# A change to a kernel

A Trainium2 kernel in Tile. Each change is traced through the code before it is run; then its result is given, and at the end why.

## The inputs

From the reference program:

~~~python
kernel_name = 'mk_flamingo_gated_d2_seqx_r8_8509d0'
~~~

The reference program's inputs, by name, type and shape:

~~~text
x: float32 [4, 512, 128]
ctx_1024: float32 [4, 77, 128]
itok_BxS_8_8191: int32 [4, 512]
itok_BxS2_1_8191: int32 [4, 77]
mask_BxSxS2_if1: int32 [4, 512, 77]
g_xattn: float32 [2]
g_ffn: float32 [2]
L0_xattn_Wq: float32 [128, 128]
L0_xattn_Wk: float32 [128, 128]
L0_xattn_Wv: float32 [128, 128]
L0_xattn_Wo: float32 [128, 128]
L0_xattn_bo: float32 [128]
L0_ffn_w_router: float32 [128, 8]
L0_ffn_w1: float32 [8, 128, 512]
L0_ffn_b1: float32 [8, 512]
L0_ffn_w2: float32 [8, 512, 128]
L0_ffn_b2: float32 [8, 128]
L1_xattn_W_q: float32 [128, 128]
L1_xattn_W_k: float32 [128, 128]
L1_xattn_W_v: float32 [128, 128]
L1_xattn_W_o: float32 [128, 128]
L1_ffn_gate_w: float32 [8, 128]
L1_ffn_w1: float32 [512, 8, 128]
L1_ffn_b1: float32 [8, 512]
L1_ffn_w2: float32 [128, 8, 512]
L1_ffn_b2: float32 [8, 128]
~~~

## The kernel

This version passes the check below.

~~~python
from contextlib import ExitStack
import concourse.bass as bass
import concourse.tile as tile
from concourse import mybir
from concourse._compat import with_exitstack
from concourse.masks import make_identity
F32 = mybir.dt.float32
I32 = mybir.dt.int32
AF = mybir.ActivationFunctionType
ALU = mybir.AluOpType
AX = mybir.AxisListType
P = 128
B, S, D = 4, 512, 128
KV = 77
H, HD = 16, 8
NT = S // P
E, F = 8, 512
NC = F // P
HB = 4
EPS = 1e-5
MASKED = -3e38
INV_SQRT_HD = 1.0 / (HD ** 0.5)
SLOPES = [(2.0 ** (-8.0 / H)) ** i for i in range(1, H + 1)]
@with_exitstack
def flamingo_kernel(ctx: ExitStack, tc: tile.TileContext, a: dict, out: bass.AP):
    nc = tc.nc
    PSUM = bass.MemoryType.PSUM
    const = ctx.enter_context(tc.tile_pool(name="const", bufs=1))
    wpool = ctx.enter_context(tc.tile_pool(name="weights", bufs=1))
    kvp = ctx.enter_context(tc.tile_pool(name="kv", bufs=2))
    big = ctx.enter_context(tc.tile_pool(name="big", bufs=2))
    act = ctx.enter_context(tc.tile_pool(name="act", bufs=2))
    small = ctx.enter_context(tc.tile_pool(name="small", bufs=2))
    ps_sc = ctx.enter_context(tc.tile_pool(name="ps_sc", bufs=2, space=PSUM))
    ps_mm = ctx.enter_context(tc.tile_pool(name="ps_mm", bufs=2, space=PSUM))
    ps_acc = ctx.enter_context(tc.tile_pool(name="ps_acc", bufs=2, space=PSUM))
    def psmm():
        return ps_mm.tile([P, 512], F32, tag="mm", name="mm")
    def psacc():
        return ps_acc.tile([P, 512], F32, tag="acc", name="acc")
    ident = const.tile([P, P], F32, tag="ident", name="ident")
    make_identity(nc, ident)
    hmask = const.tile([P, H], F32, tag="hmask", name="hmask")
    nc.vector.tensor_reduce(hmask, ident.rearrange("p (h d) -> p h d", d=HD), AX.X, ALU.add)
    hsel_ps = psmm()
    nc.tensor.transpose(hsel_ps[:H, :P], hmask, ident)
    hsel = const.tile([H, P], F32, tag="hsel", name="hsel")
    nc.vector.tensor_copy(hsel, hsel_ps[:H, :P])
    esel = const.tile([E, E, P], F32, tag="esel", name="esel")
    nc.vector.tensor_copy(esel, ident[:E, :E].unsqueeze(2).to_broadcast([E, E, P]))
    ones_row = const.tile([1, P], F32, tag="ones_row", name="ones_row")
    nc.vector.memset(ones_row, 1.0)
    mhalf = const.tile([P, NT], F32, tag="mhalf", name="mhalf")
    nc.gpsimd.memset(mhalf, -0.5)
    rank = const.tile([P, E], F32, tag="rank", name="rank")
    for e in range(E):
        nc.gpsimd.memset(rank[:, e : e + 1], float(E - e))
    slopes = const.tile([P, H], F32, tag="slopes", name="slopes")
    for h in range(H):
        nc.gpsimd.memset(slopes[:, h : h + 1], SLOPES[h])
    def load(name, shape, src, dtype=F32, pool=wpool, eng=None):
        t = pool.tile(shape, dtype, tag=name, name=name)
        (eng or nc.sync).dma_start(out=t, in_=src)
        return t
    x_sb = []
    for b in range(B):
        x_sb.append(wpool.tile([P, NT, D], F32, tag=f"x{b}", name=f"x{b}"))
    def load_x(b):
        nc.sync.dma_start(out=x_sb[b], in_=a["x"][b].rearrange("(t p) d -> p t d", p=P))
    load_x(0)
    ctxT = load("ctxT", [P, B * KV], a["ctxT"])
    W = []
    for l in range(2):
        W.append({n: load(f"{n}{l}", [D, D], a[f"{n}{l}"], eng=nc.scalar) for n in ("wq", "wk", "wv", "wo")})
        W[l]["router"] = load(f"router{l}", [D, E], a[f"router{l}"], eng=nc.scalar)
        W[l]["b1"] = load(f"b1_{l}", [P, E, NC], a[f"b1_{l}"], eng=nc.scalar)
        W[l]["b2"] = load(f"b2_{l}", [P, E], a[f"b2_{l}"], eng=nc.scalar)
    bo = load("bo", [1, D], a["bo"], eng=nc.scalar)
    gates = wpool.tile([P, 4], F32, tag="gates", name="gates")
    nc.scalar.dma_start(out=gates[:, 0:2], in_=a["g_xattn"].partition_broadcast(P))
    nc.scalar.dma_start(out=gates[:, 2:4], in_=a["g_ffn"].partition_broadcast(P))
    qpos_i = load("qpos_i", [P, B * NT], a["qpos"], dtype=I32, eng=nc.scalar)
    kpos_i = wpool.tile([P, B * KV], I32, tag="kpos_i", name="kpos_i")
    nc.scalar.dma_start(out=kpos_i, in_=a["kpos"].partition_broadcast(P))
    for l in range(2):
        W[l]["w1"] = []
        W[l]["w2"] = []
        for e in range(E):
            if l == 0 and e in (1, 3, 5):
                load_x((e + 1) // 2)
            W[l]["w1"].append(load(f"w1_{l}_{e}", [D, F], a[f"w1_{l}"][e]))
            W[l]["w2"].append(load(f"w2_{l}_{e}", [P, NC, D], a[f"w2_{l}"][e].rearrange("(c p) d -> p c d", p=P)))
    nc.scalar.activation(gates, gates, AF.Tanh)
    qpos = const.tile([P, B * NT], F32, tag="qpos", name="qpos")
    nc.vector.tensor_copy(qpos, qpos_i)
    kpos = const.tile([P, B * KV], F32, tag="kpos", name="kpos")
    nc.vector.tensor_copy(kpos, kpos_i)
    kT = []
    for l in range(2):
        ps = psmm()
        nc.tensor.matmul(ps[:, : B * KV], lhsT=W[l]["wk"], rhs=ctxT, start=True, stop=True)
        t = const.tile([P, B, KV], F32, tag=f"kT{l}", name=f"kT{l}")
        nc.scalar.copy(t.rearrange("p b k -> p (b k)"), ps[:, : B * KV])
        kT.append(t)
    def keys_values(l, b):
        kb = kvp.tile([P, H, KV], F32, tag="kb", name="kb")
        nc.gpsimd.tensor_tensor(
            kb,
            kT[l][:, b, :].unsqueeze(1).to_broadcast([P, H, KV]),
            hmask.unsqueeze(2).to_broadcast([P, H, KV]),
            ALU.mult,
        )
        ps = psmm()
        nc.tensor.matmul(ps[:KV, :D], lhsT=ctxT[:, b * KV : (b + 1) * KV], rhs=W[l]["wv"], start=True, stop=True)
        vb = kvp.tile([KV, HB, HB, 32], F32, tag="vb", name="vb")
        nc.gpsimd.memset(vb, 0.0)
        v4 = ps[:KV, :D].rearrange("k (g j d) -> k g j d", g=HB, j=HB)
        for j in range(HB):
            nc.vector.tensor_copy(vb[:, :, j, j * HD : (j + 1) * HD], v4[:, :, j, :])
        return kb, vb
    def norm_transposed(b):
        x = x_sb[b]
        mv = small.tile([P, NT, 2], F32, tag="mv", name="mv")
        for t in range(NT):
            st = small.tile([P, 6], F32, tag="st", name="st")
            nc.vector.bn_stats(st, x[:, t, :])
            nc.vector.bn_aggr(mv[:, t, :], st)
        rstd = small.tile([P, NT], F32, tag="rstd", name="rstd")
        nc.vector.tensor_scalar(rstd, mv[:, :, 1], EPS, None, ALU.add)
        nc.gpsimd.tensor_tensor(rstd, rstd, mhalf, ALU.pow)
        xn = act.tile([P, NT, D], F32, tag="xn", name="xn")
        ps = psmm()
        for t in range(NT):
            nc.vector.tensor_scalar(
                xn[:, t, :], x[:, t, :], mv[:, t, 0:1], rstd[:, t : t + 1], ALU.subtract, ALU.mult
            )
            nc.tensor.transpose(ps[:, t * P : (t + 1) * P], xn[:, t, :], ident)
        xnT = act.tile([P, S], F32, tag="xnT", name="xnT")
        nc.vector.tensor_copy(xnT, ps)
        return xnT
    class Attention:
        def __init__(self, l, b):
            self.l, self.b = l, b
        def project(self):
            l, b = self.l, self.b
            self.kb, self.vb = keys_values(l, b)
            if l == 1:
                msk = small.tile([P, NT, KV], I32, tag="msk", name="msk")
                nc.sync.dma_start(out=msk, in_=a["mask"][b].rearrange("(t p) k -> p t k", p=P))
                nd = small.tile([P, NT, KV], F32, tag="nd", name="nd")
                for t in range(NT):
                    nc.vector.tensor_scalar(
                        nd[:, t, :], kpos[:, b * KV : (b + 1) * KV], qpos[:, b * NT + t : b * NT + t + 1], None,
                        ALU.subtract,
                    )
                self.nd = small.tile([P, NT, KV], F32, tag="ndm", name="ndm")
                nc.gpsimd.memset(self.nd, MASKED)
                nc.vector.copy_predicated(self.nd, msk, nd)
            xnT = norm_transposed(b)
            ps = psmm()
            nc.tensor.matmul(ps, lhsT=W[l]["wq"], rhs=xnT, start=True, stop=True)
            self.qT = act.tile([P, S], F32, tag="qT", name="qT")
            nc.vector.tensor_scalar(self.qT, ps, INV_SQRT_HD, None, ALU.mult)
            self.s = [None] * NT
            self.den = small.tile([P, NT, H], F32, tag="den", name="den")
        def scores(self, t):
            s = big.tile([P, H, KV], F32, tag="s", name="s", bufs=5)
            self.s[t] = s
            if self.l == 1:
                bias = big.tile([P, H, KV], F32, tag="bias", name="bias", bufs=2)
                nc.gpsimd.tensor_tensor(
                    bias,
                    self.nd[:, t, :].unsqueeze(1).to_broadcast([P, H, KV]),
                    slopes.unsqueeze(2).to_broadcast([P, H, KV]),
                    ALU.mult,
                )
            for half in range(2):
                ps = ps_sc.tile([P, 2, 512], F32, tag="sc", name="sc")
                for g in range(2):
                    h0 = half * 8 + g * HB
                    nc.tensor.matmul(
                        ps[:, g, : HB * KV],
                        lhsT=self.qT[:, t * P : (t + 1) * P],
                        rhs=self.kb[:, h0 : h0 + HB, :].rearrange("p h k -> p (h k)"),
                        start=True,
                        stop=True,
                    )
                hs = slice(half * 8, half * 8 + 8)
                view = ps[:, :, : HB * KV].rearrange("p g (h k) -> p g h k", k=KV)
                s4 = s[:, hs, :].rearrange("p (g h) k -> p g h k", g=2)
                mx = small.tile([P, 2, HB], F32, tag="mx", name="mx", bufs=4)
                mxb = mx.unsqueeze(3).to_broadcast([P, 2, HB, KV])
                if self.l == 0:
                    nc.vector.tensor_reduce(mx, view, AX.X, ALU.max)
                    nc.vector.tensor_tensor(s4, view, mxb, ALU.subtract)
                else:
                    nc.vector.tensor_tensor(
                        s4, view, bias[:, hs, :].rearrange("p (g h) k -> p g h k", g=2), ALU.add
                    )
                    nc.vector.tensor_reduce(mx, s4, AX.X, ALU.max)
                    nc.gpsimd.tensor_tensor(s4, s4, mxb, ALU.subtract)
        def exps(self):
            for t in range(NT):
                flat = self.s[t].rearrange("p h k -> p (h k)")
                nc.scalar.activation(flat, flat, AF.Exp)
            for t in range(NT):
                nc.vector.tensor_reduce(self.den[:, t, :], self.s[t], AX.X, ALU.add)
            den = self.den.rearrange("p t h -> p (t h)")
            if self.l == 1:
                nc.vector.tensor_scalar(den, den, 1.0, None, ALU.add)
            nc.vector.reciprocal(den, den)
            self.o_ps = psacc()
        def values(self, n):
            g, j = n % HB, n // HB
            h = g * HB + j
            ps = psmm()
            for t in range(NT):
                nc.tensor.transpose(ps[:KV, t * P : (t + 1) * P], self.s[t][:, h, :], ident)
            eT = act.tile([KV, S], F32, tag="eT", name="eT", bufs=4)
            if n % 2:
                nc.vector.tensor_copy(eT, ps[:KV, :])
            else:
                nc.scalar.copy(eT, ps[:KV, :])
            nc.tensor.matmul(
                self.o_ps[g * 32 : (g + 1) * 32, :], lhsT=self.vb[:, g, j, :], rhs=eT, start=(j == 0), stop=(j == HB - 1)
            )
        def finish(self):
            l, x = self.l, x_sb[self.b]
            ps = psmm()
            for t in range(NT):
                nc.tensor.transpose(ps[:H, t * P : (t + 1) * P], self.den[:, t, :], ident)
            rT = small.tile([H, S], F32, tag="rT", name="rT")
            nc.scalar.copy(rT, ps[:H, :])
            ps = psmm()
            nc.tensor.matmul(ps, lhsT=hsel, rhs=rT, start=True, stop=True)
            rb = act.tile([P, S], F32, tag="rb", name="rb", bufs=1)
            nc.scalar.copy(rb, ps)
            oT = act.tile([P, S], F32, tag="oT", name="oT", bufs=1)
            nc.vector.tensor_tensor(oT, self.o_ps, rb, ALU.mult)
            ps = psmm()
            for t in range(NT):
                ts = slice(t * P, (t + 1) * P)
                nc.tensor.matmul(ps[:, ts], lhsT=oT[:, ts], rhs=W[l]["wo"], start=True, stop=(l == 1))
                if l == 0:
                    nc.tensor.matmul(ps[:, ts], lhsT=ones_row, rhs=bo, start=False, stop=True)
            xf = x.rearrange("p t d -> p (t d)")
            nc.vector.scalar_tensor_tensor(xf, ps, gates[:, l : l + 1], xf, ALU.mult, ALU.add)
    class Experts:
        def __init__(self, l, b):
            self.l, self.b = l, b
        def route(self):
            l = self.l
            self.xnT = norm_transposed(self.b)
            ps = psmm()
            lg = ps[:, : NT * E].rearrange("p (t e) -> p t e", e=E)
            for t in range(NT):
                nc.tensor.matmul(
                    lg[:, t, :], lhsT=self.xnT[:, t * P : (t + 1) * P], rhs=W[l]["router"], start=True, stop=True
                )
            def sm(name, shape=(P, NT, E)):
                return small.tile(list(shape), F32, tag=name, name=name, bufs=1)
            def wide(v):
                return v.unsqueeze(2).to_broadcast([P, NT, E])
            rank_b = rank.unsqueeze(1).to_broadcast([P, NT, E])
            p = sm("prob")
            r1 = sm("r1", (P, NT))
            nc.vector.tensor_reduce(r1, lg, AX.X, ALU.max)
            nc.vector.tensor_tensor(p, lg, wide(r1), ALU.subtract)
            nc.scalar.activation(p, p, AF.Exp)
            r2 = sm("r2", (P, NT))
            nc.vector.tensor_reduce(r2, p, AX.X, ALU.add)
            nc.vector.reciprocal(r2, r2)
            nc.vector.tensor_tensor(p, p, wide(r2), ALU.mult)
            def first(q, n):
                m = sm(f"m{n}", (P, NT))
                nc.vector.tensor_reduce(m, q, AX.X, ALU.max)
                s = sm(f"s{n}")
                nc.vector.tensor_tensor(s, q, wide(m), ALU.is_equal)
                nc.vector.tensor_tensor(s, s, rank_b, ALU.mult)
                c = sm(f"c{n}", (P, NT))
                nc.vector.tensor_reduce(c, s, AX.X, ALU.max)
                o = sm(f"o{n}")
                nc.vector.tensor_tensor(o, s, wide(c), ALU.is_equal)
                return o
            o1 = first(p, 1)
            q = sm("q")
            nc.vector.scalar_tensor_tensor(q, o1, -2.0, p, ALU.mult, ALU.add)
            o2 = first(q, 2)
            w = sm("w")
            nc.vector.tensor_tensor(w, o1, o2, ALU.add)
            nc.vector.tensor_tensor(w, w, p, ALU.mult)
            ps = psmm()
            for t in range(NT):
                nc.tensor.transpose(ps[:E, t * P : (t + 1) * P], w[:, t, :], ident)
            self.wT = small.tile([E, S], F32, tag="wT", name="wT")
            nc.vector.tensor_copy(self.wT, ps[:E, :])
            self.h = {}
            self.accT = act.tile([P, S], F32, tag="accT", name="accT")
        def up(self, e):
            l = self.l
            h = act.tile([P, NC, S], F32, tag="h", name="h", bufs=2)
            self.h[e] = h
            for c in range(NC):
                ps = psmm()
                nc.tensor.matmul(ps, lhsT=W[l]["w1"][e][:, c * P : (c + 1) * P], rhs=self.xnT, start=True, stop=True)
                nc.scalar.activation(h[:, c, :], ps, AF.Gelu_apprx_tanh, bias=W[l]["b1"][:, e, c : c + 1])
        def down(self, e):
            l = self.l
            ps = psmm()
            nc.tensor.matmul(ps, lhsT=esel[:, e, :], rhs=self.wT, start=True, stop=True)
            wb = act.tile([P, S], F32, tag="wb", name="wb")
            nc.scalar.copy(wb, ps)
            h = self.h.pop(e)
            y = psacc()
            for c in range(NC):
                nc.tensor.matmul(y, lhsT=W[l]["w2"][e][:, c, :], rhs=h[:, c, :], start=(c == 0), stop=(c == NC - 1))
            pr = self.accT if e == 0 else act.tile([P, S], F32, tag="pr", name="pr")
            nc.vector.scalar_tensor_tensor(pr, y, W[l]["b2"][:, e : e + 1], wb, ALU.add, ALU.mult)
            if e:
                nc.gpsimd.tensor_tensor(self.accT, self.accT, pr, ALU.add)
        def finish(self):
            l, x = self.l, x_sb[self.b]
            ps = psmm()
            for t in range(NT):
                ts = slice(t * P, (t + 1) * P)
                nc.tensor.transpose(ps[:, ts], self.accT[:, ts], ident)
            xf = x.rearrange("p t d -> p (t d)")
            nc.vector.scalar_tensor_tensor(xf, ps, gates[:, 2 + l : 3 + l], xf, ALU.mult, ALU.add)
            if l == 1:
                nc.sync.dma_start(out=out[self.b].rearrange("(t p) d -> p t d", p=P), in_=x)
    steps = [(l, b) for l in range(2) for b in range(B)]
    def attention_parts(at):
        return [
            [at.project],
            [lambda: at.scores(0), lambda: at.scores(1)],
            [lambda: at.scores(2), lambda: at.scores(3)],
            [at.exps],
            [lambda n=n: at.values(n) for n in range(0, 6)],
            [lambda n=n: at.values(n) for n in range(6, 12)],
            [lambda n=n: at.values(n) for n in range(12, 16)],
            [at.finish],
        ]
    parts = attention_parts(Attention(*steps[0]))
    for part in parts:
        for f in part:
            f()
    ex = Experts(*steps[0])
    ex.route()
    for i, step in enumerate(steps):
        parts = attention_parts(Attention(*steps[i + 1])) if i + 1 < len(steps) else [[]] * E
        ex.up(0)
        for e in range(E):
            for f in parts[e]:
                f()
            if e + 1 < E:
                ex.up(e + 1)
            ex.down(e)
        done = ex
        if i + 1 < len(steps):
            ex = Experts(*steps[i + 1])
            ex.route()
        done.finish()
_OUT = ((B, S, D), "float32")
def _laid_out(i):
    import numpy as np
    def c(v):
        return np.ascontiguousarray(v)
    i = {k: np.asarray(v) for k, v in i.items()}
    a = {
        "x": c(i["x"]),
        "ctxT": c(i["ctx_1024"].reshape(B * KV, D).T),
        "qpos": c(i["itok_BxS_8_8191"].reshape(B * NT, P).T),
        "kpos": c(i["itok_BxS2_1_8191"].reshape(B * KV)),
        "mask": c(i["mask_BxSxS2_if1"]),
        "g_xattn": c(i["g_xattn"]),
        "g_ffn": c(i["g_ffn"]),
        "bo": c(i["L0_xattn_bo"].reshape(1, D)),
        "router0": c(i["L0_ffn_w_router"]),
        "router1": c(i["L1_ffn_gate_w"].T),
        "w1_0": c(i["L0_ffn_w1"]),
        "w2_0": c(i["L0_ffn_w2"]),
        "w1_1": c(i["L1_ffn_w1"].transpose(1, 2, 0)),
        "w2_1": c(i["L1_ffn_w2"].transpose(1, 2, 0)),
    }
    for l, names in enumerate((("Wq", "Wk", "Wv", "Wo"), ("W_q", "W_k", "W_v", "W_o"))):
        for n, m in zip(("wq", "wk", "wv", "wo"), names):
            a[f"{n}{l}"] = c(i[f"L{l}_xattn_{m}"].T)
        a[f"b1_{l}"] = c(i[f"L{l}_ffn_b1"].reshape(E, NC, P).transpose(2, 0, 1))
        a[f"b2_{l}"] = c(i[f"L{l}_ffn_b2"].T)
    return a
def kernel(**inputs):
    import concourse.bacc as bacc
    from concourse.bass_utils import run_bass_kernel_spmd
    nc = bacc.Bacc("TRN2", target_bir_lowering=False, num_devices=1)
    arrays, args = {}, {}
    for name, v in _laid_out(inputs).items():
        arrays[f"in_{name}"] = v
        args[name] = nc.dram_tensor(f"in_{name}", v.shape, mybir.dt.from_np(v.dtype), kind="ExternalInput").ap()
    out = nc.dram_tensor("out_0", _OUT[0], F32, kind="ExternalOutput").ap()
    with tile.TileContext(nc) as tc:
        flamingo_kernel(tc, args, out)
    r = run_bass_kernel_spmd(nc, [arrays], core_ids=[0])
    return r.results[0]["out_0"]
~~~

## The check

Each version is built for the chip and then run in the instruction-level simulator with its race detector on. The run must end, and the outputs must be finite and agree with the reference within bounds. A version can fail by a data race, a semaphore race, a deadlock, NaN or inf, wrong values, a read of memory that it has not written, or a refusal by the build. The simulator fills memory that was never written with NaN and refuses most reads of bytes that still belong to an earlier tile. Tile gives a tile its slot at its first write; tiles of one tag take their slots in the order in which the code first writes them, while other ready work may be reordered; a deadlock over slots is found when the kernel is built. The race detector takes semaphore waits and drains, with what follows from them, as order. Queue order serves between TensorE's matmuls and transposes, except in the row-tile case below; on another engine it does not order a compute instruction's write after an earlier compute instruction's read, whatever the distance. It also counts as data races, when nothing orders them, two engines on one PSUM bank and 32-partition quadrant, reads included; two matmuls from different row tiles of one tiling mode into one bank and quadrant; and two Pool instructions in which different Q7 cores both read or both write the same 16 partitions, the cores being counted from each operand's start partition. A wait on an engine's compute instruction covers its earlier compute instructions. Most reads of SBUF or PSUM bytes last written under another tensor's name are refused, padding included.

## Change 1, to the kernel above

~~~diff
--- before.py
+++ after.py
@@ -21,6 +21,14 @@
 MASKED = -3e38
 INV_SQRT_HD = 1.0 / (HD ** 0.5)
 SLOPES = [(2.0 ** (-8.0 / H)) ** i for i in range(1, H + 1)]
+CAP = B * S
+REGION = 4096
+UNUSED = CAP
+NFULL, NTAIL = 15, 9
+NBLK = NFULL + NTAIL
+W2_AT, B1_AT, B2_AT = F, 2 * F, 2 * F + NC
+WROW = 2 * F + NC + D
+BIG = 1000.0
 @with_exitstack
 def flamingo_kernel(ctx: ExitStack, tc: tile.TileContext, a: dict, out: bass.AP):
     nc = tc.nc
@@ -31,9 +39,13 @@
     big = ctx.enter_context(tc.tile_pool(name="big", bufs=2))
     act = ctx.enter_context(tc.tile_pool(name="act", bufs=2))
     small = ctx.enter_context(tc.tile_pool(name="small", bufs=2))
+    blk = ctx.enter_context(tc.tile_pool(name="blk", bufs=2))
+    dram = ctx.enter_context(tc.tile_pool(name="dram", bufs=1, space=bass.MemoryType.DRAM))
     ps_sc = ctx.enter_context(tc.tile_pool(name="ps_sc", bufs=2, space=PSUM))
     ps_mm = ctx.enter_context(tc.tile_pool(name="ps_mm", bufs=2, space=PSUM))
     ps_acc = ctx.enter_context(tc.tile_pool(name="ps_acc", bufs=2, space=PSUM))
+    def pssc():
+        return ps_sc.tile([P, 2, 512], F32, tag="sc", name="sc")
     def psmm():
         return ps_mm.tile([P, 512], F32, tag="mm", name="mm")
     def psacc():
@@ -46,8 +58,6 @@
     nc.tensor.transpose(hsel_ps[:H, :P], hmask, ident)
     hsel = const.tile([H, P], F32, tag="hsel", name="hsel")
     nc.vector.tensor_copy(hsel, hsel_ps[:H, :P])
-    esel = const.tile([E, E, P], F32, tag="esel", name="esel")
-    nc.vector.tensor_copy(esel, ident[:E, :E].unsqueeze(2).to_broadcast([E, E, P]))
     ones_row = const.tile([1, P], F32, tag="ones_row", name="ones_row")
     nc.vector.memset(ones_row, 1.0)
     mhalf = const.tile([P, NT], F32, tag="mhalf", name="mhalf")
@@ -58,6 +68,58 @@
     slopes = const.tile([P, H], F32, tag="slopes", name="slopes")
     for h in range(H):
         nc.gpsimd.memset(slopes[:, h : h + 1], SLOPES[h])
+    ones = const.tile([P, P], F32, tag="ones", name="ones")
+    nc.vector.memset(ones, 1.0)
+    upper = const.tile([P, P], F32, tag="upper", name="upper")
+    nc.gpsimd.affine_select(
+        upper, ones, pattern=[[1, P]], compare_op=ALU.is_gt, fill=0.0, base=0, channel_multiplier=-1
+    )
+    region = const.tile([P, E], F32, tag="region", name="region")
+    below = const.tile([P, E, E], F32, tag="below", name="below")
+    nc.gpsimd.memset(below, 0.0)
+    for e in range(E):
+        nc.gpsimd.memset(region[:, e : e + 1], float(REGION * e))
+        if e:
+            nc.gpsimd.memset(below[:, e, :e], 1.0)
+    def counted(name, shape, pattern, base=0, channel_multiplier=0):
+        t = const.tile(shape, F32, tag=name, name=name)
+        nc.gpsimd.iota(
+            t, pattern=pattern, base=base, channel_multiplier=channel_multiplier,
+            allow_small_or_imprecise_dtypes=True,
+        )
+        return t
+    mark = counted("mark", [P, 16], [[P, 16]])
+    nth = counted("nth", [P, E, 8], [[0, E], [1, 8]])
+    block_no = counted("block_no", [P, 1], [[0, 1]], channel_multiplier=1)
+    row_of = counted("row_of", [P, E, 8], [[REGION, E], [256, 8]], base=-UNUSED)
+    odd_i = const.tile([P, 1], I32, tag="odd_i", name="odd_i")
+    nc.gpsimd.iota(odd_i, pattern=[[0, 1]], base=NFULL, channel_multiplier=1)
+    nc.vector.tensor_scalar(odd_i, odd_i, 1, None, ALU.bitwise_and)
+    second = const.tile([P, 1], F32, tag="second", name="second")
+    nc.vector.tensor_copy(second, odd_i)
+    half_no = const.tile([P, 1], F32, tag="half_no", name="half_no")
+    nc.vector.tensor_tensor(half_no, block_no, second, ALU.subtract)
+    nc.vector.tensor_scalar(half_no, half_no, -0.5, 0.5 * NFULL, ALU.mult, ALU.add)
+    late = const.tile([P, 1], F32, tag="late", name="late")
+    nc.vector.tensor_scalar(late, block_no, float(NFULL), None, ALU.is_ge)
+    full_no = const.tile([P, 1], F32, tag="full_no", name="full_no")
+    nc.vector.tensor_tensor(full_no, half_no, late, ALU.mult)
+    nc.vector.tensor_tensor(full_no, full_no, block_no, ALU.add)
+    nc.vector.tensor_tensor(second, second, late, ALU.mult)
+    nc.vector.tensor_scalar(second, second, float(P), None, ALU.mult)
+    full_row = const.tile([P, E * 8], F32, tag="full_row", name="full_row")
+    nc.vector.tensor_scalar(full_row, row_of.rearrange("p e i -> p (e i)"), second, None, ALU.add)
+    xg = dram.tile([E * REGION, D], F32, tag="xg", name="xg")
+    yg = dram.tile([E * REGION, D], F32, tag="yg", name="yg")
+    zero = const.tile([P, CAP], F32, tag="zero", name="zero")
+    nc.gpsimd.memset(zero, 0.0)
+    for e in range(E):
+        nc.gpsimd.dma_start(
+            out=xg[e * REGION : e * REGION + CAP, :].rearrange("(p r) d -> p (r d)", p=P), in_=zero
+        )
+    nc.gpsimd.dma_start(
+        out=xg[UNUSED : UNUSED + 256, :].rearrange("(p r) d -> p (r d)", p=P), in_=zero[:, : 2 * D]
+    )
     def load(name, shape, src, dtype=F32, pool=wpool, eng=None):
         t = pool.tile(shape, dtype, tag=name, name=name)
         (eng or nc.sync).dma_start(out=t, in_=src)
@@ -73,8 +135,6 @@
     for l in range(2):
         W.append({n: load(f"{n}{l}", [D, D], a[f"{n}{l}"], eng=nc.scalar) for n in ("wq", "wk", "wv", "wo")})
         W[l]["router"] = load(f"router{l}", [D, E], a[f"router{l}"], eng=nc.scalar)
-        W[l]["b1"] = load(f"b1_{l}", [P, E, NC], a[f"b1_{l}"], eng=nc.scalar)
-        W[l]["b2"] = load(f"b2_{l}", [P, E], a[f"b2_{l}"], eng=nc.scalar)
     bo = load("bo", [1, D], a["bo"], eng=nc.scalar)
     gates = wpool.tile([P, 4], F32, tag="gates", name="gates")
     nc.scalar.dma_start(out=gates[:, 0:2], in_=a["g_xattn"].partition_broadcast(P))
@@ -82,14 +142,8 @@
     qpos_i = load("qpos_i", [P, B * NT], a["qpos"], dtype=I32, eng=nc.scalar)
     kpos_i = wpool.tile([P, B * KV], I32, tag="kpos_i", name="kpos_i")
     nc.scalar.dma_start(out=kpos_i, in_=a["kpos"].partition_broadcast(P))
-    for l in range(2):
-        W[l]["w1"] = []
-        W[l]["w2"] = []
-        for e in range(E):
-            if l == 0 and e in (1, 3, 5):
-                load_x((e + 1) // 2)
-            W[l]["w1"].append(load(f"w1_{l}_{e}", [D, F], a[f"w1_{l}"][e]))
-            W[l]["w2"].append(load(f"w2_{l}_{e}", [P, NC, D], a[f"w2_{l}"][e].rearrange("(c p) d -> p c d", p=P)))
+    for b in range(1, B):
+        load_x(b)
     nc.scalar.activation(gates, gates, AF.Tanh)
     qpos = const.tile([P, B * NT], F32, tag="qpos", name="qpos")
     nc.vector.tensor_copy(qpos, qpos_i)
@@ -137,7 +191,7 @@
             nc.tensor.transpose(ps[:, t * P : (t + 1) * P], xn[:, t, :], ident)
         xnT = act.tile([P, S], F32, tag="xnT", name="xnT")
         nc.vector.tensor_copy(xnT, ps)
-        return xnT
+        return xn, xnT
     class Attention:
         def __init__(self, l, b):
             self.l, self.b = l, b
@@ -156,7 +210,7 @@
                 self.nd = small.tile([P, NT, KV], F32, tag="ndm", name="ndm")
                 nc.gpsimd.memset(self.nd, MASKED)
                 nc.vector.copy_predicated(self.nd, msk, nd)
-            xnT = norm_transposed(b)
+            _, xnT = norm_transposed(b)
             ps = psmm()
             nc.tensor.matmul(ps, lhsT=W[l]["wq"], rhs=xnT, start=True, stop=True)
             self.qT = act.tile([P, S], F32, tag="qT", name="qT")
@@ -164,7 +218,7 @@
             self.s = [None] * NT
             self.den = small.tile([P, NT, H], F32, tag="den", name="den")
         def scores(self, t):
-            s = big.tile([P, H, KV], F32, tag="s", name="s", bufs=5)
+            s = big.tile([P, H, KV], F32, tag="s", name="s", bufs=8)
             self.s[t] = s
             if self.l == 1:
                 bias = big.tile([P, H, KV], F32, tag="bias", name="bias", bufs=2)
@@ -175,7 +229,7 @@
                     ALU.mult,
                 )
             for half in range(2):
-                ps = ps_sc.tile([P, 2, 512], F32, tag="sc", name="sc")
+                ps = pssc()
                 for g in range(2):
                     h0 = half * 8 + g * HB
                     nc.tensor.matmul(
@@ -210,20 +264,23 @@
                 nc.vector.tensor_scalar(den, den, 1.0, None, ALU.add)
             nc.vector.reciprocal(den, den)
             self.o_ps = psacc()
-        def values(self, n):
-            g, j = n % HB, n // HB
-            h = g * HB + j
-            ps = psmm()
-            for t in range(NT):
-                nc.tensor.transpose(ps[:KV, t * P : (t + 1) * P], self.s[t][:, h, :], ident)
-            eT = act.tile([KV, S], F32, tag="eT", name="eT", bufs=4)
-            if n % 2:
-                nc.vector.tensor_copy(eT, ps[:KV, :])
-            else:
-                nc.scalar.copy(eT, ps[:KV, :])
-            nc.tensor.matmul(
-                self.o_ps[g * 32 : (g + 1) * 32, :], lhsT=self.vb[:, g, j, :], rhs=eT, start=(j == 0), stop=(j == HB - 1)
-            )
+        def values(self, j):
+            eTs = []
+            for g in range(HB):
+                ps = psmm()
+                for t in range(NT):
+                    nc.tensor.transpose(ps[:KV, t * P : (t + 1) * P], self.s[t][:, g * HB + j, :], ident)
+                eT = act.tile([KV, S], F32, tag="eT", name="eT", bufs=8)
+                if g % 2:
+                    nc.vector.tensor_copy(eT, ps[:KV, :])
+                else:
+                    nc.scalar.copy(eT, ps[:KV, :])
+                eTs.append(eT)
+            for g in range(HB):
+                nc.tensor.matmul(
+                    self.o_ps[g * 32 : (g + 1) * 32, :], lhsT=self.vb[:, g, j, :], rhs=eTs[g],
+                    start=(j == 0), stop=(j == HB - 1),
+                )
         def finish(self):
             l, x = self.l, x_sb[self.b]
             ps = psmm()
@@ -245,20 +302,23 @@
                     nc.tensor.matmul(ps[:, ts], lhsT=ones_row, rhs=bo, start=False, stop=True)
             xf = x.rearrange("p t d -> p (t d)")
             nc.vector.scalar_tensor_tensor(xf, ps, gates[:, l : l + 1], xf, ALU.mult, ALU.add)
-    class Experts:
-        def __init__(self, l, b):
-            self.l, self.b = l, b
-        def route(self):
+    class Routing:
+        def __init__(self, l):
+            self.l = l
+            self.rows, self.gw = [], []
+            self.carry = None
+            self.scatters = []
+        def batch(self, b):
             l = self.l
-            self.xnT = norm_transposed(self.b)
+            xn, xnT = norm_transposed(b)
             ps = psmm()
             lg = ps[:, : NT * E].rearrange("p (t e) -> p t e", e=E)
             for t in range(NT):
                 nc.tensor.matmul(
-                    lg[:, t, :], lhsT=self.xnT[:, t * P : (t + 1) * P], rhs=W[l]["router"], start=True, stop=True
+                    lg[:, t, :], lhsT=xnT[:, t * P : (t + 1) * P], rhs=W[l]["router"], start=True, stop=True
                 )
             def sm(name, shape=(P, NT, E)):
-                return small.tile(list(shape), F32, tag=name, name=name, bufs=1)
+                return small.tile(list(shape), F32, tag=name, name=name, bufs=2)
             def wide(v):
                 return v.unsqueeze(2).to_broadcast([P, NT, E])
             rank_b = rank.unsqueeze(1).to_broadcast([P, NT, E])
@@ -271,95 +331,228 @@
             nc.vector.tensor_reduce(r2, p, AX.X, ALU.add)
             nc.vector.reciprocal(r2, r2)
             nc.vector.tensor_tensor(p, p, wide(r2), ALU.mult)
+            gw = const.tile([P, 2, NT], F32, tag=f"gw{l}_{b}", name="gw")
+            pick = sm("pick", (P, 2, NT, E))
             def first(q, n):
-                m = sm(f"m{n}", (P, NT))
+                m = gw[:, n, :]
                 nc.vector.tensor_reduce(m, q, AX.X, ALU.max)
                 s = sm(f"s{n}")
                 nc.vector.tensor_tensor(s, q, wide(m), ALU.is_equal)
                 nc.vector.tensor_tensor(s, s, rank_b, ALU.mult)
                 c = sm(f"c{n}", (P, NT))
                 nc.vector.tensor_reduce(c, s, AX.X, ALU.max)
-                o = sm(f"o{n}")
-                nc.vector.tensor_tensor(o, s, wide(c), ALU.is_equal)
-                return o
-            o1 = first(p, 1)
+                nc.vector.tensor_tensor(pick[:, n], s, wide(c), ALU.is_equal)
+            first(p, 0)
             q = sm("q")
-            nc.vector.scalar_tensor_tensor(q, o1, -2.0, p, ALU.mult, ALU.add)
-            o2 = first(q, 2)
-            w = sm("w")
-            nc.vector.tensor_tensor(w, o1, o2, ALU.add)
-            nc.vector.tensor_tensor(w, w, p, ALU.mult)
-            ps = psmm()
-            for t in range(NT):
-                nc.tensor.transpose(ps[:E, t * P : (t + 1) * P], w[:, t, :], ident)
-            self.wT = small.tile([E, S], F32, tag="wT", name="wT")
-            nc.vector.tensor_copy(self.wT, ps[:E, :])
-            self.h = {}
-            self.accT = act.tile([P, S], F32, tag="accT", name="accT")
-        def up(self, e):
-            l = self.l
-            h = act.tile([P, NC, S], F32, tag="h", name="h", bufs=2)
-            self.h[e] = h
-            for c in range(NC):
-                ps = psmm()
-                nc.tensor.matmul(ps, lhsT=W[l]["w1"][e][:, c * P : (c + 1) * P], rhs=self.xnT, start=True, stop=True)
-                nc.scalar.activation(h[:, c, :], ps, AF.Gelu_apprx_tanh, bias=W[l]["b1"][:, e, c : c + 1])
-        def down(self, e):
-            l = self.l
-            ps = psmm()
-            nc.tensor.matmul(ps, lhsT=esel[:, e, :], rhs=self.wT, start=True, stop=True)
-            wb = act.tile([P, S], F32, tag="wb", name="wb")
-            nc.scalar.copy(wb, ps)
-            h = self.h.pop(e)
+            nc.vector.scalar_tensor_tensor(q, pick[:, 0], -2.0, p, ALU.mult, ALU.add)
+            first(q, 1)
+            nc.vector.tensor_scalar(gw, gw, gates[:, 2 + l : 3 + l], None, ALU.mult)
+            self.gw.append(gw)
+            m = sm("m")
+            nc.vector.tensor_tensor(m, pick[:, 0], pick[:, 1], ALU.add)
+            before = sm("before", (P, NT + 1, E))
+            if self.carry is None:
+                nc.vector.memset(before[:, 0, :], 0.0)
+            else:
+                nc.vector.tensor_copy(before[:, 0, :], self.carry)
+            for t in range(NT):
+                nc.vector.tensor_tensor(before[:, t + 1, :], before[:, t, :], m[:, t, :], ALU.add)
+            self.carry = before[:, NT, :]
+            ps = psmm()
+            place = ps[:, : NT * E]
+            nc.tensor.matmul(place, lhsT=upper, rhs=m.rearrange("p t e -> p (t e)"), start=True, stop=False)
+            nc.tensor.matmul(
+                place, lhsT=ones, rhs=before[:, :NT, :].rearrange("p t e -> p (t e)"), start=False, stop=True
+            )
+            if b == B - 1:
+                self.table()
+            pl = sm("pl")
+            nc.vector.tensor_tensor(
+                pl, place.rearrange("p (t e) -> p t e", e=E), region.unsqueeze(1).to_broadcast([P, NT, E]), ALU.add
+            )
+            nc.vector.tensor_tensor(pick, pick, pl.unsqueeze(1).to_broadcast([P, 2, NT, E]), ALU.mult)
+            rf = sm("rf", (P, 2, NT))
+            nc.vector.tensor_reduce(rf, pick, AX.X, ALU.add)
+            rows = const.tile([P, 2, NT], I32, tag=f"rows{l}_{b}", name="rows")
+            nc.vector.tensor_copy(rows, rf)
+            self.rows.append(rows)
+            for t in range(NT):
+                for k in range(2):
+                    i = nc.gpsimd.indirect_dma_start(
+                        out=xg[:, :],
+                        out_offset=bass.IndirectOffsetOnAxis(ap=rows[:, k, t : t + 1], axis=0),
+                        in_=xn[:, t, :],
+                        in_offset=None,
+                    )
+                    for other in self.scatters:
+                        tc.declare_no_dep(i.ins, other.ins, reason="each pair has a row of its own")
+                    self.scatters.append(i)
+        def table(self):
+            def sm(name, shape):
+                return small.tile(list(shape), F32, tag=name, name=name, bufs=1)
+            ps = psmm()
+            n = ps[:, :E]
+            nc.tensor.matmul(n, lhsT=ones, rhs=self.carry, start=True, stop=True)
+            over = sm("over", (P, E, 16))
+            nc.vector.tensor_tensor(
+                over, n.unsqueeze(2).to_broadcast([P, E, 16]), mark.unsqueeze(1).to_broadcast([P, E, 16]), ALU.is_gt
+            )
+            o4 = over.rearrange("p e (i two) -> p e i two", two=2)
+            ft = sm("ft", (P, 2, E))
+            nc.vector.tensor_reduce(ft[:, 0, :], o4[:, :, :, 1], AX.X, ALU.add)
+            nc.vector.tensor_reduce(ft[:, 1, :], o4[:, :, :, 0], AX.X, ALU.add)
+            nc.vector.tensor_tensor(ft[:, 1, :], ft[:, 1, :], ft[:, 0, :], ALU.subtract)
+            low = sm("low", (P, 2, E, E))
+            for k in range(2):
+                nc.vector.tensor_tensor(
+                    low[:, k], ft[:, k, :].unsqueeze(1).to_broadcast([P, E, E]), below, ALU.mult
+                )
+            first = sm("first", (P, 2, E))
+            nc.vector.tensor_reduce(first, low, AX.X, ALU.add)
+            at = sm("at", (P, E, 8))
+            nc.vector.tensor_scalar(at, o4[:, :, :, 1], -BIG, BIG, ALU.mult, ALU.add)
+            nc.vector.tensor_tensor(at, at, first[:, 0, :].unsqueeze(2).to_broadcast([P, E, 8]), ALU.add)
+            nc.vector.tensor_tensor(at, at, nth, ALU.add)
+            hit = sm("hit", (P, 9 * E))
+            nc.vector.scalar_tensor_tensor(
+                hit[:, : 8 * E], at.rearrange("p e i -> p (e i)"), full_no, full_row, ALU.is_equal, ALU.mult
+            )
+            tail = sm("tail", (P, E))
+            nc.vector.tensor_scalar(tail, ft[:, 1, :], -BIG, BIG + NBLK - 1, ALU.mult, ALU.add)
+            nc.vector.tensor_tensor(tail, tail, first[:, 1, :], ALU.subtract)
+            row = sm("row", (P, E))
+            nc.vector.scalar_tensor_tensor(row, ft[:, 0, :], 256.0, row_of[:, :, 0], ALU.mult, ALU.add)
+            nc.vector.scalar_tensor_tensor(hit[:, 8 * E :], tail, block_no, row, ALU.is_equal, ALU.mult)
+            begin = sm("begin", (P, 1))
+            nc.vector.tensor_reduce(begin, hit, AX.X, ALU.add)
+            ps = psmm()
+            nc.tensor.transpose(ps[:1, :P], begin, ident)
+            begins = small.tile([1, NBLK], I32, tag="begins", name="begins", bufs=1)
+            nc.vector.tensor_scalar(begins, ps[:1, :NBLK], float(UNUSED), None, ALU.add)
+            _, self.begins = nc.values_load_multi_w_load_instructions(
+                begins, engines=(mybir.EngineType.SP,), min_val=0, max_val=(E - 1) * REGION + CAP - P,
+                skip_runtime_bounds_check_because="it is a block's first row, from a table of such rows",
+            )
+    class Blocks:
+        def __init__(self, routing):
+            self.r, self.l = routing, routing.l
+            self.w, self.x, self.xT, self.h = {}, {}, {}, {}
+        def size(self, i):
+            return 2 if i < NFULL else 1
+        def load(self, i):
+            if i >= NBLK:
+                return
+            n, begin = self.size(i), self.r.begins[i]
+            w = blk.tile([P, WROW], F32, tag="w", name="w", bufs=4)
+            e = nc.s_assert_within(
+                begin >> 12, 0, E - 1, skip_runtime_bounds_check_because="a row lies in the region of an expert"
+            )
+            nc.sync.dma_start(out=w, in_=a[f"experts{self.l}"][bass.ds(e * P, P), :])
+            x = blk.tile([P, 2, D], F32, tag="xb", name="xb", bufs=4)
+            nc.sync.dma_start(out=x[:, :n, :], in_=xg[bass.ds(begin, n * P), :].rearrange("(s p) d -> p s d", p=P))
+            self.w[i], self.x[i] = w, x
+        def turn(self, i):
+            if i >= NBLK:
+                return
+            n, x = self.size(i), self.x.pop(i)
+            ps = psmm()
+            for s in range(n):
+                nc.tensor.transpose(ps[:, s * P : (s + 1) * P], x[:, s, :], ident)
+            xT = blk.tile([P, 2 * P], F32, tag="xbT", name="xbT", bufs=2)
+            nc.vector.tensor_copy(xT[:, : n * P], ps[:, : n * P])
+            self.xT[i] = xT
+        def up(self, i):
+            if i >= NBLK:
+                return
+            n, w, xT = self.size(i) * P, self.w[i], self.xT.pop(i)
+            h = blk.tile([P, NC, 2 * P], F32, tag="h", name="h", bufs=2)
+            self.h[i] = h
+            for half in range(2):
+                ps = pssc()
+                for g in range(2):
+                    c = 2 * half + g
+                    nc.tensor.matmul(
+                        ps[:, g, :n], lhsT=w[:, c * P : (c + 1) * P], rhs=xT[:, :n], start=True, stop=True
+                    )
+                    nc.scalar.activation(
+                        h[:, c, :n], ps[:, g, :n], AF.Gelu_apprx_tanh, bias=w[:, B1_AT + c : B1_AT + c + 1]
+                    )
+        def down(self, i):
+            n, w, h = self.size(i), self.w.pop(i), self.h.pop(i)
             y = psacc()
-            for c in range(NC):
-                nc.tensor.matmul(y, lhsT=W[l]["w2"][e][:, c, :], rhs=h[:, c, :], start=(c == 0), stop=(c == NC - 1))
-            pr = self.accT if e == 0 else act.tile([P, S], F32, tag="pr", name="pr")
-            nc.vector.scalar_tensor_tensor(pr, y, W[l]["b2"][:, e : e + 1], wb, ALU.add, ALU.mult)
-            if e:
-                nc.gpsimd.tensor_tensor(self.accT, self.accT, pr, ALU.add)
-        def finish(self):
-            l, x = self.l, x_sb[self.b]
-            ps = psmm()
-            for t in range(NT):
-                ts = slice(t * P, (t + 1) * P)
-                nc.tensor.transpose(ps[:, ts], self.accT[:, ts], ident)
-            xf = x.rearrange("p t d -> p (t d)")
-            nc.vector.scalar_tensor_tensor(xf, ps, gates[:, 2 + l : 3 + l], xf, ALU.mult, ALU.add)
-            if l == 1:
-                nc.sync.dma_start(out=out[self.b].rearrange("(t p) d -> p t d", p=P), in_=x)
-    steps = [(l, b) for l in range(2) for b in range(B)]
-    def attention_parts(at):
-        return [
-            [at.project],
-            [lambda: at.scores(0), lambda: at.scores(1)],
-            [lambda: at.scores(2), lambda: at.scores(3)],
-            [at.exps],
-            [lambda n=n: at.values(n) for n in range(0, 6)],
-            [lambda n=n: at.values(n) for n in range(6, 12)],
-            [lambda n=n: at.values(n) for n in range(12, 16)],
-            [at.finish],
-        ]
-    parts = attention_parts(Attention(*steps[0]))
-    for part in parts:
-        for f in part:
-            f()
-    ex = Experts(*steps[0])
-    ex.route()
-    for i, step in enumerate(steps):
-        parts = attention_parts(Attention(*steps[i + 1])) if i + 1 < len(steps) else [[]] * E
-        ex.up(0)
-        for e in range(E):
-            for f in parts[e]:
-                f()
-            if e + 1 < E:
-                ex.up(e + 1)
-            ex.down(e)
-        done = ex
-        if i + 1 < len(steps):
-            ex = Experts(*steps[i + 1])
-            ex.route()
-        done.finish()
+            for s in range(n):
+                for c in range(NC):
+                    nc.tensor.matmul(
+                        y[:, s * P : (s + 1) * P],
+                        lhsT=h[:, c, s * P : (s + 1) * P],
+                        rhs=w[:, W2_AT + c * P : W2_AT + (c + 1) * P],
+                        start=(c == 0),
+                        stop=(c == NC - 1),
+                    )
+            yb = blk.tile([P, 2, D], F32, tag="yb", name="yb", bufs=3)
+            nc.vector.tensor_tensor(
+                yb[:, :n, :],
+                y[:, : n * P].rearrange("p (s d) -> p s d", s=n),
+                w[:, B2_AT:].unsqueeze(1).to_broadcast([P, n, D]),
+                ALU.add,
+            )
+            nc.sync.dma_start(
+                out=yg[bass.ds(self.r.begins[i], n * P), :].rearrange("(s p) d -> p s d", p=P), in_=yb[:, :n, :]
+            )
+        def run(self):
+            for i in range(3):
+                self.load(i)
+            self.turn(0)
+            self.up(0)
+            for i in range(NBLK):
+                self.load(i + 3)
+                self.turn(i + 1)
+                self.up(i + 1)
+                self.down(i)
+    def combine(routing, b):
+        x, rows, gw = x_sb[b], routing.rows[b], routing.gw[b]
+        y = big.tile([P, 2, NT, D], F32, tag="y", name="y")
+        for t in range(NT):
+            for k in range(2):
+                nc.gpsimd.indirect_dma_start(
+                    out=y[:, k, t, :],
+                    out_offset=None,
+                    in_=yg[:, :],
+                    in_offset=bass.IndirectOffsetOnAxis(ap=rows[:, k, t : t + 1], axis=0),
+                )
+        for t in range(NT):
+            for k in range(2):
+                nc.vector.scalar_tensor_tensor(
+                    x[:, t, :], y[:, k, t, :], gw[:, k, t : t + 1], x[:, t, :], ALU.mult, ALU.add
+                )
+        if routing.l == 1:
+            nc.sync.dma_start(out=out[b].rearrange("(t p) d -> p t d", p=P), in_=x)
+    routing = None
+    for l in range(2):
+        earlier, routing = routing, Routing(l)
+        at = [Attention(l, b) for b in range(B)]
+        def begin(b):
+            if earlier is not None:
+                combine(earlier, b)
+            at[b].project()
+        begin(0)
+        for t in range(NT):
+            at[0].scores(t)
+        at[0].exps()
+        for b in range(B):
+            if b + 1 < B:
+                begin(b + 1)
+            for j in range(HB):
+                if b + 1 < B:
+                    at[b + 1].scores(j)
+                at[b].values(j)
+            at[b].finish()
+            if b + 1 < B:
+                at[b + 1].exps()
+            routing.batch(b)
+        Blocks(routing).run()
+    for b in range(B):
+        combine(routing, b)
 _OUT = ((B, S, D), "float32")
 def _laid_out(i):
     import numpy as np
@@ -377,16 +570,19 @@
         "bo": c(i["L0_xattn_bo"].reshape(1, D)),
         "router0": c(i["L0_ffn_w_router"]),
         "router1": c(i["L1_ffn_gate_w"].T),
-        "w1_0": c(i["L0_ffn_w1"]),
-        "w2_0": c(i["L0_ffn_w2"]),
-        "w1_1": c(i["L1_ffn_w1"].transpose(1, 2, 0)),
-        "w2_1": c(i["L1_ffn_w2"].transpose(1, 2, 0)),
     }
     for l, names in enumerate((("Wq", "Wk", "Wv", "Wo"), ("W_q", "W_k", "W_v", "W_o"))):
         for n, m in zip(("wq", "wk", "wv", "wo"), names):
             a[f"{n}{l}"] = c(i[f"L{l}_xattn_{m}"].T)
-        a[f"b1_{l}"] = c(i[f"L{l}_ffn_b1"].reshape(E, NC, P).transpose(2, 0, 1))
-        a[f"b2_{l}"] = c(i[f"L{l}_ffn_b2"].T)
+    w1 = (i["L0_ffn_w1"], i["L1_ffn_w1"].transpose(1, 2, 0))
+    w2 = (i["L0_ffn_w2"], i["L1_ffn_w2"].transpose(1, 2, 0))
+    for l in range(2):
+        rows = np.empty((E, P, WROW), np.float32)
+        rows[:, :, :W2_AT] = w1[l]
+        rows[:, :, W2_AT:B1_AT] = w2[l].reshape(E, NC, P, D).transpose(0, 2, 1, 3).reshape(E, P, NC * D)
+        rows[:, :, B1_AT:B2_AT] = i[f"L{l}_ffn_b1"].reshape(E, NC, P).transpose(0, 2, 1)
+        rows[:, :, B2_AT:] = i[f"L{l}_ffn_b2"][:, None, :]
+        a[f"experts{l}"] = rows.reshape(E * P, WROW)
     return a
 def kernel(**inputs):
     import concourse.bacc as bacc
~~~

### Trace

1. Hunks in order.
 - Constants: CAP=2048, REGION=4096, UNUSED=2048, NFULL=15, NTAIL=9, NBLK=24, WROW=512+512+4+128=1156.
 - Pools `blk` and `dram` are added. `pssc` wraps tag `sc`, and `esel` goes.
 - New constants: `ones`, `upper`, `region`, `below`, `mark`, `nth`, `block_no`, `row_of`, and the block-number columns `second`, `half_no`, `late`, `full_no`, `full_row`.
 - DRAM tiles `xg` and `yg` are added. `xg` gets zeros.
 - Resident expert weights go. `norm_transposed` also returns `xn`. Tag `s` goes to 8 slots and `eT` to 8. `values` now handles four heads.
 - `Routing` computes a row per token and expert, scatters `xn` into `xg`, and `table` computes 24 block starts.
 - `Blocks` loads weights and rows at register offsets and writes `yg`. `combine` gathers from `yg` into `x`.
 - The host packs `experts0` and `experts1`.

2. Space. PSUM has sc 2x2, mm 2 and acc 2 banks, which is 8. SBUF in KiB, about: const 17, weights 16, kv 14, big 56 (s 38.5, bias 9.6, y 8), act 32, small 17, blk 35 (w 18, h 8, the rest 9). The sum is near 187, against about 208 usable as the Trainium skill's SBUF page gives it. The margin exceeds 5 KiB.

3. Is there a slot deadlock in the last batch? `place` holds one mm slot. `table()` first writes `n` in the other, and its transpose then wants a slot while `place`, whose last reader `pl` stands after `table()` in the code, may still hold its own. The transpose reads `begin`, which is computed from `over`, the only reader of `n`, so the slot of `n` is free by then; `pl` needs only `place` and `region`, so it is also ready work that can be scheduled before the transpose. No cycle forms.

4. Scores slots. `at[b+1].scores(j)` writes four `s` tiles while `at[b]` still reads four, so 8 slots are used. The four of `at[b]` end with `values(3)`, before the scores of b+2. The `carry` in `before` (2 slots) is copied by the next batch before its slot recurs. For `values`, four `eT` per j with 8 slots cover two trips.

5. Scatter order. `declare_no_dep` lifts only pairs in `self.scatters` of one layer. The rows of one layer are distinct: `upper` counts earlier partitions, `ones` times `before` counts earlier groups, and `region` separates experts. The first scatter keeps its dependence on the zero fill, and in layer 1 on the layer-0 loads. Later scatters issue from the same Pool queue behind that wait. Block loads follow through Tile's tracking of `xg`.

6. Operands of `table`. `over` takes `n` from PSUM and `mark` from SBUF, a single PSUM tensor input. `begins` reads PSUM and writes int32 SBUF. No Pool instruction touches PSUM. The DMAs move between DRAM and SBUF or, for `yg`, SBUF and DRAM.

7. How many blocks are there? With c = ceil(n/128), `ft[:,0]` counts marks of odd index below n, which is floor(c/2), and `ft[:,1]` is c mod 2. The n sum to 4096 over eight experts, so sum c is at most 39. With F full and T tails, 2F+T <= 39 and T <= 8. If F exceeds 15, the extra needs 2(F-15)+T <= 9 small blocks, which is exactly NTAIL. The budget fits provided each extra full block is split over two adjacent slots.

8. Is the split right? The lines are `nc.vector.tensor_tensor(half_no, block_no, second, ALU.subtract)` and `tensor_scalar(half_no, half_no, -0.5, 0.5 * NFULL, ALU.mult, ALU.add)`, then `full_no = half_no*late + block_no`. `second` is (15+p)&1.
 - p=0: late=0, so full_no=0. p=14: full_no=14.
 - p=15: second=0, half_no=-7.5+7.5=0, full_no=15, offset 0.
 - p=16: second=1, half_no=-0.5*15+7.5=0, full_no=16, offset 128.
 - p=17: second=0, half_no=-8.5+7.5=-1, full_no=16, offset 0.
 - p=18: second=1, half_no=-8.5+7.5=-1, full_no=17, offset 128.
 - p=23: second=0, half_no=-11.5+7.5=-4, full_no=19, offset 0.
 The second half of full block 15 belongs to no slot. p=16 would have to carry number 15 and instead carries 16.

9. Does a later line cover the missing half? `at` equals `first + nth` for each real full block and is compared with `full_no` alone. `full_row` adds `second*128`. The tails match `block_no` from 23 downwards and start at `256*ft[:,0]`, beyond every full block. So nothing loads rows 128 to 255 of full block 15. When F=16, p=16 matches number 16, which no expert has; unless a tail uses that slot, `hit` sums to zero and the block start becomes UNUSED.

10. Is number 15 reached by the data? F is the sum over experts of floor(ceil(n/128)/2), about n/256 rounded to nearest. The n/256 sum to 16. With every expert between 385 and 640 pairs, each contributes 2 and F=16. Uneven routing can move it to 15 or 17. F<=15 in both layers is needed to escape. The printed lines do not fix the routing, but a value of 16 or above in at least one layer is the ordinary case.

11. What follows? A full block exists only if n > 128(2i+1), so its second half holds at least one real row. `down` never writes those rows of `yg`, and only `xg` gets a zero fill. In layer 0 `combine` gathers them through `rows`. The DRAM tile was never written there, so the gather meets the simulator's NaN in those rows of `yg`. If only layer 1 is affected, the rows may hold a layer-0 result, giving finite wrong values, or still NaN.

12. Remaining places. In `up`, each `g` has its own bank and the activation follows its matmul. In `down`, groups s=0 and s=1 share a bank but run one after the other with disjoint columns, so clearing the bits costs the finished group nothing, as the skill's PSUM page describes. `begin >> 12` gives the expert, and UNUSED gives 0. The host packing matches W2_AT, B1_AT and B2_AT.

13. Forecast. The slot order and the scatters close. The block numbering leaves out half of full block 15 whenever a layer has 16 or more, which near-even routing brings about. The first sign should be NaN gathered from unwritten rows of `yg`. A refusal of that read as unwritten memory, or stale finite values from layer 1 alone, comes behind it. A pass needs 15 or fewer full blocks in both layers.

Verdict before the run: it produces NaN or inf (chance of passing: 10 in 100).

### Result

The version produced NaN or inf.

~~~text
NonfiniteError: yg_176 has 384 nan elements, 2.34375% of the runs that the gather moves
~~~

## Trying a fix

Step 8 found it. The 384 NaN elements in `yg_176` are three 128-element rows; 2.34375% is 384 of one gather's 128 x 128. The `half_no` line subtracts `second`, so slot 16 gets 16. Adding it gives -8.5 + 7.5 = -1, hence number 15, offset 128.

~~~diff
--- before.py
+++ after.py
@@ -99,5 +99,5 @@
     nc.vector.tensor_copy(second, odd_i)
     half_no = const.tile([P, 1], F32, tag="half_no", name="half_no")
-    nc.vector.tensor_tensor(half_no, block_no, second, ALU.subtract)
+    nc.vector.tensor_tensor(half_no, block_no, second, ALU.add)
     nc.vector.tensor_scalar(half_no, half_no, -0.5, 0.5 * NFULL, ALU.mult, ALU.add)
     late = const.tile([P, 1], F32, tag="late", name="late")
~~~

Slots 15 to 23 now carry 15, 15, 16, 16, 17, 17, 18, 18, 19 with offsets 0 and 128 in turn, so every extra full block has both halves. With F=16 at most 7 tails take slots 23 to 17, clear of 15 and 16. Slots, space and waits stay unchanged. The remaining risk is a fault in layer 1 or the last gathers, which the first run may not have reached. Chance of passing: 90 in 100.

The patched version passed the check.

The pass confirms that the half block now has a slot and that no other fault fails the check with these inputs. Number 19 stands in one slot and needs none: F is at most 19, so the last full block is number 18. Counts above the ones drawn stay untested, and the patched version was not run on a chip. The patch cures the fault: it changes the sign of one operand, adds no order and gives up nothing of the change. The printed code shows no other place to mend.

## Why change 1 failed

The deciding rule is the code's own arithmetic: a table of fixed slots has to name every half block that holds rows, because `down` writes only the rows that a slot names. As `yg` has no zero fill, the gap shows as NaN; a zero fill would only turn it into wrong finite values. Before the change every expert ran over all tokens, so no table could leave rows out. A chip would be harmed too: the expert's result for those tokens is never computed, and the gather takes whatever DRAM holds.

The trace in hindsight. The forecast was right, by the real cause. Step 8 decided it by running the slots past the changeover, and step 9 found no other line covering the half. Step 7's budget recounts: at most 39 units, leaving 39-30=9 small slots. Step 9's open clause about a tail closes as well: with F=16, T is at most 7, so no tail reaches slot 16.

Step 10 rested on a guess about the routing. The result shows that unwritten rows were gathered, so some layer had 16 or more full blocks. Layer 0 is likely, since nothing had written `yg` before it. The program was built and ran as far as a gather, which bears out step 3 on the slots and step 2 on the space.

To carry over. Where fixed block slots are mapped to data blocks by arithmetic with a changeover, evaluate the map at the last slot before it and the first three after it, and check that every half block that can hold rows has a slot, at counts above the full-slot limit.
